# A change to a kernel

A Trainium2 kernel in raw Bass. Each change is traced through the code before it is run; then its result is given, and at the end why.

## The inputs

From the reference program:

~~~python
kernel_name = 'mk_seq_postln_d2_jaxref_r8_d93e1b'
~~~

The reference program's inputs, by name, type and shape:

~~~text
L0_attn_hidden_states: float32 [4, 256, 256]
L0_attn_Wq_a: float32 [256, 192]
L0_attn_q_norm_w: float32 [192]
L0_attn_Wq_b: float32 [192, 3072]
L0_attn_Wk_rope: float32 [256, 64]
L0_attn_Wkv_a: float32 [256, 64]
L0_attn_kv_norm_w: float32 [64]
L0_attn_Wkv_b: float32 [64, 4096]
L0_attn_Wo: float32 [2048, 256]
L0_ffn_gate_w: float32 [16, 256]
L0_ffn_gate_up_proj: float32 [16, 256, 256]
L0_ffn_down_proj: float32 [16, 128, 256]
L1_attn_Wq: float32 [256, 2048]
L1_attn_Wk: float32 [256, 512]
L1_attn_Wv: float32 [256, 512]
L1_attn_Wo: float32 [2048, 256]
L1_attn_bo: float32 [256]
L1_ffn_weight: float32 [256, 256]
L1_ffn_bias: float32 [256]
~~~

## The kernel

This version passes the check below. Parts that the changes do not touch are left out, as marked.

~~~python
from contextlib import ExitStack
import numpy as np
import concourse.bass as bass
from concourse import mybir
F32 = mybir.dt.float32
F32R = mybir.dt.float32r
BF16 = mybir.dt.bfloat16
ALU = mybir.AluOpType
ACT = mybir.ActivationFunctionType
AX_X = mybir.AxisListType.X
P = 128
B, T, D = 4, 256, 256
NT = B * T // P
KD = D // P
H = 16
PAIRS = H // 2
NOPE, ROPE, DV = 128, 64, 128
QL, KVL = 192, 64
KQ = QL // 2
DQ = 128
G = 4
E, FF = 16, 128
LN_EPS, RMS_EPS = 1e-5, 1e-6
NEG = -1e30
ROUTE_STEPS, FFN_STEPS, N_CONSTS = 21, 6, 9
HEAD = QL + 2 * KVL
PROJ = QL + KVL + ROPE
def shape_constants():
    pos = np.arange(T, dtype=np.float32)
    def angles(dim):
        inv = (np.float32(1.0) / np.float32(10000.0) ** (np.arange(0, dim, 2, dtype=np.float32) / np.float32(dim)))
        return (pos[:, None] * inv.astype(np.float32)[None, :]).astype(np.float32)
    a0, a1 = angles(ROPE), angles(DQ)
    c0, s0, c1, s1 = (f(a).astype(np.float32) for a in (a0, a1) for f in (np.cos, np.sin))
    one, zero = np.ones((T, KVL), np.float32), np.zeros((T, KVL), np.float32)
# ... lines 36 to 42 left out
    def parts(x):
        out, rest = [], x.astype(np.float32)
        for _ in range(3):
            hi = ((rest.view(np.uint32) + np.uint32(0x8000)) & np.uint32(0xFFFF0000)).view(np.float32)
            out.append(hi)
            rest = (rest - hi).astype(np.float32)
        return out
# ... lines 50 to 60 left out
def raw(ap):
    return ap.bitcast(F32)
def program(nc, a, out):
    with ExitStack() as ctx:
        build(nc, a, out, ctx)
def build(nc, a, out, ctx):
    def sb(name, shape, dt=F32, stack=ctx):
        return stack.enter_context(nc.sbuf_tensor(name, shape, dt))
    def sem(name):
        return ctx.enter_context(nc.semaphore(name))
    def sems(prefix, names):
        return dict(**{n: sem(f"{prefix}_{n}") for n in names.split()})
# ... lines 73 to 102 left out
    bank = ctx.enter_context(nc.psum_tensor("bank", [P, 8, 512], F32))
# ... lines 104 to 136 left out
    with ExitStack() as layer0:
        ctxT0 = sb("ctxT0", [P, PAIRS, B * T], F32, layer0)
    with ExitStack() as moe:
        wq1_raw = sb("wq1_raw", [P, KD, H * DQ], F32, moe)
# ... lines 141 to 168 left out
    def wo_raw_of(at):
        return wo_full if at["layer"] == 0 else wo1_raw
    def ctx_parts(layer, t):
        if layer == 0:
            return (ctx_hi1[:, 0:PAIRS], ctx_lo1[:, 0:PAIRS]) if t % 2 else (ctx_lo0[:, 0:PAIRS], ctx_lo0[:, PAIRS:H])
        if t % 2:
            return [x[:].rearrange("p k (h n) -> p (k h) n", n=P) for x in (latT_hi, latT_lo)]
        return ctx_hi0[:], ctx_lo0[:]
    ffn_w = probs[:].rearrange("p a h n -> p (a h n)")[:, 0:2 * D].rearrange("p (a n) -> p a n", a=2)
    ffn_bw = probsT[:].rearrange("p a h n -> p (a h n)")[:, 0:2 * D].rearrange("p (a n) -> p a n", a=2)
    comb_dram = nc.dram_tensor("comb_dram", (E, B * T), F32, kind="Internal").ap()
# ... lines 180 to 194 left out
    def attention(name, layer):
        names = ("w_hi_done w_lo_done q_done cos_done swap_done sin_done q_ready scores_done max_step max_ready "
                 "q_summed q_hi_done k_hi_done k_copied capped masked exp_done inv_ready probs_ready probsT_done "
                 "probsT_copied ctx_done ctx_norm ctxT_done "
                 "ctx_copied wo_hi_done wo_lo_done wo_lo_rest ctx_hi_done ctx_lo_done").split()
        return dict(layer=layer, **{n: sem(f"{name}_{n}") for n in names})
    at0, at1 = attention("a0", 0), attention("a1", 1)
    def scores_of(par):
        return bank[:, 2 * par:2 * par + 2, 0:3 * P]
    probsT_bank = bank[:, 4:6, 0:3 * P]
    CTX, QRY = 6, 7
    def pair_view(ap):
        return ap.rearrange("p (h t) -> p h t", h=2)
    def all_of(x, par):
        return x[:, 2 * par:2 * par + 2, :].rearrange("p a n -> p (a n)")[:, 0:6 * P]
    def keys_first(par):
        return probs[:, par, :, :].rearrange("p h n -> p (h n)")
    ctx_banks = bank[:, 4:6, 0:2 * (DV + 1)].rearrange("p h (t n) -> p h t n", t=2)
    def query_bank(p, b):
        return 4 + b if isinstance(p, int) and p == 0 and b < 2 else QRY
    def xT_bank(turn, b):
        return b if turn == 0 else 4 + b
    def perm_in(x, k, heads):
        return x[:, k, :].rearrange("p (h j e) -> p h e j", h=heads, e=2)
    def perm_out(x, k):
        return x[:, k, :].rearrange("p (h e j) -> p h e j", e=2, j=DQ // 2)
    def steps(eng, body):
        def pair(p, first, more):
            for b in range(B):
                body(p, b, 4 * p + b, (lambda k, b=b: not first or b >= k), True, more)
        pair(0, True, True)
        with eng.Fori(1, PAIRS - 1) as p:
            pair(p, False, True)
        pair(PAIRS - 1, False, False)
        for b in range(3):
            body(PAIRS, b, 4 * PAIRS + b, (lambda k, b=b: k > b), False, False)
    def ahead(p, b, more):
        if b == 0:
            return p, B - 1
        return (p + 1, b - 1) if more else None
    def forward(p, b, k):
        return (p, b + k) if b + k < B else (p + 1, b + k - B)
    def back(p, b, k):
        return (p, b - k) if b >= k else (p - 1, b - k + B)
    def three_pass(eng, dst, s_hi, s_lo, m_hi, m_lo, start, stop):
        eng.matmul(dst, s_hi, m_hi, start=start, stop=False, skip_group_check=True)
        eng.matmul(dst, s_hi, m_lo, start=False, stop=False, skip_group_check=True)
        return eng.matmul(dst, s_lo, m_hi, start=False, stop=stop, skip_group_check=True)
    def pe_transpose_x(eng, turn, b):
        if turn == 0:
            eng.wait_ge(x_in[b], 16)
            if b == 0:
                eng.wait_ge(ld["ident_in"], 16)
        else:
            eng.wait_ge(ln["x_new"], NT * (turn - 1) + 2 * b + 2)
        for k in range(KD):
            for j in range(2):
                mm = eng.transpose(bank[:, xT_bank(turn, b), k * T + j * P:k * T + j * P + P],
                                   x_tok[:, 2 * b + j, k * P:k * P + P], ident[:])
        mm.then_inc(ln["xT_done"], 1)
    def pe_project_out(eng, at):
        turn, parts = (0, PAIRS) if at["layer"] == 0 else (2, H)
        for t in range(NT):
            c_hi, c_lo = ctx_parts(at["layer"], t)
# ... lines 259 to 282 left out
    def pe_queries(eng, at, p, b):
# ... lines 284 to 286 left out
        if b == 0:
            eng.wait_ge(at["w_hi_done"], p + 1)
            eng.wait_ge(at["w_lo_done"], p + 1)
        if not (isinstance(p, int) and m < 3):
            eng.wait_ge(at["cos_done"], m)
            eng.wait_ge(at["swap_done"], m)
# ... lines 293 to 299 left out
    def pe_attention0(eng, at):
        def body(p, b, n, lag, own, more):
            if own:
                eng.wait_ge(at["q_ready"], n + 1)
                if lag(2):
                    eng.wait_ge(at["exp_done"], n - 1)
                for h in range(2):
                    dst = bank[:, 2 * (b % 2) + h, :]
                    q = qT[:, h, T * b:T * b + T]
                    eng.matmul(dst[:, 0:T], q[:, P:T], keysT[:, 0, T * b:T * b + T],
                               start=True, stop=False, skip_group_check=True)
                    eng.matmul(dst[:, T:T + P], q[:, 0:P], keysT[:, 0, T * b:T * b + P],
                               start=False, stop=False, skip_group_check=True)
                    mm = eng.matmul(dst[:, P:3 * P], ident_bf[:], mask_bf[:],
                                    start=False, stop=True, skip_group_check=True)
                mm.then_inc(at["scores_done"], 1)
            if own and ahead(p, b, more):
                pe_queries(eng, at, *ahead(p, b, more))
            if lag(1):
                eng.wait_ge(at["probs_ready"], n)
                if lag(2):
                    eng.wait_ge(at["probsT_copied"], n - 1)
                for h in range(2):
                    pr = probs[:, (b - 1) % 2, h, :]
                    dst = probsT_bank[:, h, :]
                    eng.transpose(dst[:, 0:P], pr[:, T:T + P], ident[:])
                    eng.transpose(dst[:, P:T], pr[:, 0:P], ident[:])
                    mm = eng.transpose(dst[:, T:T + P], pr[:, P:T], ident[:])
                mm.then_inc(at["probsT_done"], 1)
            if lag(2):
                b2 = (b - 2) % B
                eng.wait_ge(at["probsT_copied"], n - 1)
                if lag(3):
                    eng.wait_ge(at["ctx_copied"], n - 2)
                values = [key_tok[:, (2 * b2 + j + 4) % NT, 0:KVL] for j in range(2)]
                for h in range(2):
                    pt = probsT[:, b % 2, h, :]
                    dst = bank[64 * h:64 * h + 64, CTX, 0:T]
                    eng.matmul(dst, values[0], pt[:, 0:T], start=True, stop=False, skip_group_check=True)
                    mm = eng.matmul(dst[:, P:T], values[1], pt[:, T:T + P],
                                    start=False, stop=True, skip_group_check=True)
                mm.then_inc(at["ctx_done"], 1)
        steps(eng, body)
    def pe_attention1(eng, at):
        def body(p, b, n, lag, own, more):
            par = b % 2
            if own:
                eng.wait_ge(at["q_ready"], n + 1)
                eng.wait_ge(at["k_copied"], n + 1)
                if lag(2):
                    eng.wait_ge(at["capped"], n - 1)
                for tile in range(2):
                    dst = bank[:, 2 * par + tile, 0:(2 - tile) * T]
                    keys = slice(tile * P, tile * P + P)
                    queries = slice(T * b + tile * P, T * b + T)
                    three_pass(eng, dst, k_hi[:, par, keys], k_lo[:, par, keys], q_hi[:, :, queries],
                               q_lo[:, :, queries], True, False)
                    mm = eng.matmul(dst, alibi_keys[:, keys], alibi_queries[:, bass.ds(2 * p, 2), tile * P:T],
                                    start=False, stop=True, skip_group_check=True)
                mm.then_inc(at["scores_done"], 1)
            if own and ahead(p, b, more):
                pe_queries(eng, at, *ahead(p, b, more))
            if lag(1):
                if lag(2):
                    eng.wait_ge(at["ctx_norm"], n - 1)
            if lag(2):
                if lag(3):
                    eng.wait_ge(at["ctx_copied"], n - 2)
                if not lag(1):
                    eng.wait_ge(at["ctx_norm"], n - 1)
                for h in range(2):
                    for tile in range(2):
                        mm = eng.transpose(bank[:, CTX, h * T + tile * P:h * T + tile * P + P],
                                           ctx_tok[:, h, tile, :], ident[:])
                mm.then_inc(at["ctxT_done"], 1)
            if lag(1):
                eng.wait_ge(at["exp_done"], n)
                p1, b1 = back(p, b, 1)
                e = keys_first(1 - par)
                values = [v_tok[:, 2 * b1 + j, bass.ds(p1 // 2, 1), :].rearrange("p g n -> p (g n)")
                          for j in range(2)]
                for h in range(2):
                    dst = [bank[:, 4 + h, tile * (DV + 1):(tile + 1) * (DV + 1)] for tile in range(2)]
                    eng.matmul(dst[0], e[:, h * T:h * T + P], values[0], start=True, stop=True,
                               skip_group_check=True)
                    eng.matmul(dst[1], e[:, h * T + P:h * T + T], values[0], start=True, stop=False,
                               skip_group_check=True)
                    mm = eng.matmul(dst[1], e[:, 2 * T + h * P:2 * T + h * P + P], values[1], start=False,
                                    stop=True, skip_group_check=True)
                mm.then_inc(at["ctx_done"], 1)
        steps(eng, body)
    def pe_first_queries(eng, at):
        for b in range(B - 1):
            pe_queries(eng, at, 0, b)
    block = ctx.enter_context(nc.Block())
    @block.tensor
    def _(pe):
# ... lines 397 to 452 left out
        pe.wait_ge(su["fold_q_copied"], H)
        pe.wait_ge(su["fold_o_copied"], PAIRS)
        pe.wait_ge(ld["bf_in"], 32)
        pe_first_queries(pe, at0)
# ... lines 457 to 462 left out
        pe.wait_ge(mo["gate_lo"], 1)
        pe.wait_ge(at0["ctx_copied"], 4 * PAIRS)
        pe_project_out(pe, at0)
        for j in range(2):
# ... lines 467 to 475 left out
        def up(e, par, first, j, between=None):
            if j == 0:
                pe.wait_ge(mo["gu_hi"], e + 1)
                pe.wait_ge(mo["gu_lo"], e + 1)
            if not first:
                pe.wait_ge(mo["silu_done"], 2 * e + j - 1)
                pe.wait_ge(mo["weighted"], 2 * e + j - 1)
# ... lines 483 to 492 left out
        def down(e, par, last=False):
            pe.wait_ge(mo["dn_hi"], e + 1)
            pe.wait_ge(mo["dn_lo"], e + 1)
            for j in range(2):
                pe.wait_ge(mo["act_hi"], 2 * e + j + 1)
                pe.wait_ge(mo["act_lo"], 2 * e + j + 1)
                for t in range(4 * j, 4 * j + 4):
# ... lines 500 to 502 left out
                    if last and t % 2:
                        mm.then_inc(ln["y_done"], 2)
            if not last:
                mm.then_inc(mo["down_done"], 1)
        def p_transposed():
            pe.wait_ge(mo["sigmoid_done"], 2)
            for t in range(NT):
                mm = pe.transpose(bank[:, 2, t * E:t * E + E], p_rows[:, t * P:t * P + P], ident[0:E, 0:E])
            mm.then_inc(mo["p_done"], 1)
# ... lines 512 to 572 left out
        pe_attention1(pe, at1)
        pe.wait_ge(at1["ctx_copied"], 4 * PAIRS)
        pe.wait_ge(ld["wo1_in"], 16)
        pe_project_out(pe, at1)
        for t in range(NT):
            if t == 0:
                pe.wait_ge(ff["bw_hi"], 1)
                pe.wait_ge(ff["bw_lo"], 1)
            if t == 2:
                pe_transpose_x(pe, 3, 3)
            pe.wait_ge(ln["xT_hi_done"], 3 * B + t // 2 + 1)
            pe.wait_ge(ln["xT_lo_done"], 3 * B + t // 2 + 1)
            pe.wait_ge(ln["y_read"], 2 * NT + 4 + t + 1 if t < 4 else 3 * NT + t - 3)
            for k in range(KD):
                mm = three_pass(pe, bank[:, t % 4, 0:D],
                                xT_hi[:, k, t * P:t * P + P], xT_lo[:, k, t * P:t * P + P],
                                w_hi[:, k, 0:D], w_lo[:, k, 0:D], k == 0, k == KD - 1)
            mm.then_inc(ln["y_done"], 1)
    def act_split_x(act, turn, b):
        act.wait_ge(ln["xT_done"], B * turn + b + 1)
        act.activation(xT_hi[:, :, T * b:T * b + T],
                       bank[:, xT_bank(turn, b), :].rearrange("p (k t) -> p k t", k=KD),
                       ACT.Copy).then_inc(ln["xT_hi_done"], 1)
    def tiles_before(b):
        return ((0, 1, 2, 3), (4, 5), (6, 7), ())[b]
    def act_split_ctx(act, at, tiles):
        turn = 2 * at["layer"]
        ctxT = ctxT0 if at["layer"] == 0 else ctxT1
        for t in tiles:
            act.wait_ge(at["ctx_copied"], 4 * (PAIRS - 1) + t // 2 + 1)
            if t == 0 and at["layer"] == 1:
                act.wait_ge(at["k_copied"], 4 * PAIRS)
            if t == 1:
                act.wait_ge(at["ctx_done"], 4 * PAIRS)
            if t >= 2:
                act.wait_ge(ln["y_done"], NT * turn + t - 1)
            act.activation(ctx_parts(at["layer"], t)[0], ctxT[:, :, t * P:t * P + P],
                           ACT.Copy).then_inc(at["ctx_hi_done"], 1)
    def act_split_wo(act, at, b):
        n = (PAIRS if at["layer"] == 0 else H) // 4
        if b == 0:
            act.wait_ge(at["w_lo_done"], PAIRS)
            if at["layer"] == 1:
                act.wait_ge(ld["wo1_in"], 16)
        act.activation(wo_hi[:, n * b:n * b + n, :], wo_raw_of(at)[:, n * b:n * b + n, :],
                       ACT.Copy).then_inc(at["wo_hi_done"], 1)
    def act_layer_norm(act, turn, at=None):
        for b in range(B):
            if at:
                act_split_ctx(act, at, [t for t in tiles_before(b) if t >= 2])
            if turn == 2 and b == 0:
                act.wait_ge(ld["ffn_in"], 16)
                for o in range(2):
                    act.activation(ffn_bw[:, o, :], ffn_w[:, o, :], ACT.Abs,
                                   accum_out=square_sum[:, 0, o:o + 1]).then_inc(ff["abs_done"], 1)
            if turn == 2 and b == 3:
                act.wait_ge(ff["bwT_done"], 1)
                act.activation(w_hi[:, :, 0:D], bank[:, 7, :].rearrange("p (k o) -> p k o", k=KD),
                               ACT.Copy).then_inc(ff["bw_hi"], 1)
            if turn < 3 and b >= 1:
                act_split_x(act, turn + 1, b - 1)
            act.wait_ge(ln["var_ready"], B * turn + b + 1)
            act.activation(deviation[:, 0, 2 * b:2 * b + 2], var_eps[:, 0, 2 * b:2 * b + 2],
                           ACT.Sqrt).then_inc(ln["sqrt_done"], 1)
        if turn < 3:
            act_split_x(act, turn + 1, B - 1)
    def act_split_w(act, at, p):
        rows = KQ if at["layer"] == 0 else P
        if not (isinstance(p, int) and p == 0):
            act.wait_ge(at["q_done"], 4 * p)
        act.activation(w_hi[0:rows, :, 0:2 * P], wq_full[0:rows, :, bass.ds(2 * P * p, 2 * P)],
                       ACT.Copy).then_inc(at["w_hi_done"], 1)
    def act_swap(act, at, p, b):
        m = 4 * p + b
        if at["layer"] == 0:
            act.wait_ge(at["cos_done"], m + 1)
        else:
            act.wait_ge(at["q_done"], m + 1)
        if not (isinstance(p, int) and m < 2):
            act.wait_ge(at["q_ready"] if at["layer"] == 0 else at["q_summed"], m - 1)
        r0, rn = (64, 32) if at["layer"] == 0 else (0, 64)
        act.activation(swapped[r0:r0 + rn, b % 2, :], bank[r0 + rn:r0 + 2 * rn, query_bank(p, b), :], ACT.Copy)
        act.activation(swapped[r0 + rn:r0 + 2 * rn, b % 2, :], bank[r0:r0 + rn, query_bank(p, b), :],
                       ACT.Copy).then_inc(at["swap_done"], 1)
    def act_split_outputs(p, b, own, more, at):
        if own and not more and b >= 1:
            act_split_wo(nc.scalar, at, b - 1)
        if not own and b == 0:
            act_split_wo(nc.scalar, at, 3)
        if not own and b == 1:
            act_split_ctx(nc.scalar, at, (0,))
    def act_attention0(act, at):
        scale = (NOPE + ROPE) ** -0.5
        def body(p, b, n, lag, own, more):
            par = b % 2
            if own:
                act.wait_ge(at["max_ready"], n + 1)
                if lag(2):
                    act.wait_ge(at["probsT_done"], n - 1)
                for h in range(2):
                    for tile, c0, c1 in ((0, 0, T), (1, T, T + P)):
                        i = 2 * tile + h
                        ins = act.activation(probs[:, par, h, c0:c1], bank[:, 2 * par + h, c0:c1], ACT.Exp,
                                             bias=neg_max[:, par, i:i + 1], scale=scale,
                                             accum_out=row_sum[:, par, i:i + 1])
                ins.then_inc(at["exp_done"], 1)
                if b == 0 and more:
                    act_split_w(act, at, p + 1)
                if ahead(p, b, more):
                    act_swap(act, at, *ahead(p, b, more))
            if lag(1):
                act.wait_ge(at["probsT_done"], n)
                if lag(3):
                    act.wait_ge(at["ctx_done"], n - 2)
                act.activation(probsT[:, (b - 1) % 2, :, :], probsT_bank, ACT.Copy).then_inc(at["probsT_copied"], 1)
            act_split_outputs(p, b, own, more, at)
        steps(act, body)
    def act_query_hi(act, at, p, b):
        m = 4 * p + b
        act.wait_ge(at["q_summed"], m + 1)
        if not (isinstance(p, int) and p == 0):
            act.wait_ge(at["scores_done"], m - 3)
        act.activation(q_hi[:, :, T * b:T * b + T], pair_view(q_sum[:, b % 2, :]), ACT.Copy).then_inc(at["q_hi_done"], 1)
    def act_attention1(act, at):
        def body(p, b, n, lag, own, more):
            par = b % 2
            if own:
                act.wait_ge(at["scores_done"], n + 1)
                if lag(2):
                    act.wait_ge(at["ctx_done"], n - 1)
                act.activation(keys_first(par), all_of(bank, par), ACT.Tanh,
                               scale=DQ ** -0.5 / 30.0).then_inc(at["capped"], 1)
                if b < 2 or more:
                    act_query_hi(act, at, *forward(p, b, 2))
                if ahead(p, b, more):
                    act_swap(act, at, *ahead(p, b, more))
                if b == 0 and more:
                    act_split_w(act, at, p + 1)
                act.wait_ge(at["masked"], n + 1)
                act.activation(keys_first(par), keys_first(par), ACT.Exp, scale=30.0).then_inc(at["exp_done"], 1)
            if lag(2):
                p2, b2 = back(p, b, 2)
                act.wait_ge(at["ctxT_done"], n - 1)
                act.activation(ctxT1[:, bass.ds(2 * p2, 2), T * b2:T * b2 + T], pair_view(bank[:, CTX, :]),
                               ACT.Copy).then_inc(at["ctx_copied"], 1)
            act_split_outputs(p, b, own, more, at)
        steps(act, body)
    def act_first_queries(act, at):
        for b in range(B - 1):
            act_swap(act, at, 0, b)
            if at["layer"] == 1 and b >= 1:
                act_query_hi(act, at, 0, b - 1)
    @block.scalar
    def _(act):
        act.wait_ge(ld["wa_in"], 48)
        act.activation(w_hi[:, :, 0:PROJ], wa_raw[:], ACT.Copy).then_inc(su["wa_hi"], 1)
        for b in range(B):
            act_split_x(act, 0, b)
        for t in range(NT):
            act.wait_ge(su["proj_done"], t + 1)
            src = bank[:, (t + 4) % NT, :]
            act.activation(squares[:, t, :], src[:, 0:QL], ACT.Square,
                           accum_out=square_sum[:, 0, t:t + 1]).then_inc(su["sq_done"], 1)
            act.activation(key_sq[:, t, :], src[:, QL:QL + KVL], ACT.Square,
                           accum_out=square_sum[:, 1, t:t + 1]).then_inc(su["sq_done"], 1)
        act.wait_ge(su["rms_var"], 2)
        act.activation(deviation[:], var_eps[:], ACT.Sqrt).then_inc(su["rms_sqrt"], 1)
        for b in range(B):
            act.wait_ge(su["latT_done"], b + 1)
            act.activation(latT_hi[0:KQ, :, T * b:T * b + T], bank[0:KQ, b, :].rearrange("p (k t) -> p k t", k=2),
                           ACT.Copy).then_inc(su["latT_hi_done"], 1)
            act.activation(keysT[:, 0, T * b:T * b + T], bank[:, 4 + b, 0:T],
                           ACT.Copy).then_inc(su["keysT_copied"], 1)
        for h in range(H):
            if h == 8:
                act.wait_ge(su["rope_cols"], 2)
                act.wait_ge(su["fold_q_copied"], 2)
                act_split_w(act, at0, 0)
            act.wait_ge(su["headT_done"], h + 1)
            if h >= 4:
                act.wait_ge(su["fold_done"], h - 3)
            act.activation(headT[:, h % 4, :], bank[:, 4 + h % 4, 0:QL + 2 * KVL],
                           ACT.Copy).then_inc(su["headT_copied"], 1)
        act.wait_ge(su["fold_q_copied"], H)
        act_first_queries(act, at0)
        act_attention0(act, at0)
        act.wait_ge(mo["gateT_done"], 1)
        act.wait_ge(mo["gate_zero"], 2)
        act.activation(gate_hi[:, :, 0:E], bank[:, 4, 0:KD * E].rearrange("p (k e) -> p k e", k=KD),
                       ACT.Copy).then_inc(mo["gate_hi"], 1)
        def gate_up_hi(e, par, i, first):
            act.wait_ge(expert_in[par], 32 * (i + 1))
            if not first:
                act.wait_ge(mo["up_done"], 2 * e - 2)
            act.activation(w_hi[:, par, :], wgu_raw[:, par, :], ACT.Copy).then_inc(mo["gu_hi"], 1)
        def down_hi(e, par, first):
            if not first:
                act.wait_ge(mo["down_done"], e - 1)
            act.activation(wdn_hi[:, par, :], wdn_raw[:, par, :], ACT.Copy).then_inc(mo["dn_hi"], 1)
        def activations(e, par, first):
            for j in range(2):
                act.wait_ge(mo["up_done"], 2 * e + j + 1)
                if not first:
                    act.wait_ge(mo["act_lo"], 2 * e + j - 1)
                act.activation(silu[:, j, :], bank[:, 4 + 2 * j, :], ACT.Silu).then_inc(mo["silu_done"], 1)
            if first:
                act.wait_ge(mo["combT_done"], 1)
                act.activation(p_rows[:].rearrange("e (a n) -> e a n", a=2), bank[0:E, 0:2, :],
                               ACT.Copy).then_inc(mo["combT_copied"], 1)
            for j in range(2):
                act.wait_ge(mo["act"], 2 * e + j + 1)
                if j == 0 and not first:
                    act.wait_ge(mo["down_done"], e - 1)
                act.activation(latT_hi[:, par, 512 * j:512 * j + 512], silu[:, j, :],
                               ACT.Copy).then_inc(mo["act_hi"], 1)
        act_split_ctx(act, at0, (1,))
        act.wait_ge(at0["q_done"], 4 * PAIRS)
        gate_up_hi(0, 0, 0, True)
        down_hi(0, 0, True)
        gate_up_hi(1, 1, 0, True)
        down_hi(1, 1, True)
        act_layer_norm(act, 0, at0)
        for j in range(2):
            act.wait_ge(mo["logits_done"], j + 1)
            act.activation(p_rows[:, 512 * j:512 * j + 512], bank[0:E, j, :],
                           ACT.Sigmoid).then_inc(mo["sigmoid_done"], 1)
# ... lines 799 to 833 left out
    def dve_split_x(dve, turn, b):
        dve.wait_ge(ln["xT_hi_done"], B * turn + b + 1)
        sl = (slice(None), slice(None), slice(T * b, T * b + T))
        dve.tensor_tensor(xT_lo[sl], bank[:, xT_bank(turn, b), :].rearrange("p (k t) -> p k t", k=KD),
                          raw(xT_hi[sl]), ALU.subtract).then_inc(ln["xT_lo_done"], 1)
    def dve_binarise(dve):
        n_step = [0]
        def step(ins):
            n_step[0] += 1
            ins.then_inc(ff["step"], 1)
            dve.wait_ge(ff["step"], n_step[0])
# ... lines 845 to 853 left out
    def dve_split_ctx(dve, at, tiles):
        ctxT = ctxT0 if at["layer"] == 0 else ctxT1
        for t in tiles:
            c_hi, c_lo = ctx_parts(at["layer"], t)
            dve.wait_ge(at["ctx_hi_done"], t + 1)
            dve.tensor_tensor(c_lo, ctxT[:, :, t * P:t * P + P], raw(c_hi),
                              ALU.subtract).then_inc(at["ctx_lo_done"], 1)
    def split_wo_low(eng, at, quarter):
        n = (PAIRS if at["layer"] == 0 else H) // 4
        some = slice(n * quarter, n * quarter + n)
        eng.wait_ge(at["wo_hi_done"], quarter + 1)
        if at["layer"] == 1:
            eng.wait_ge(at["scores_done"], 4 * PAIRS)
        eng.tensor_tensor(wo_lo[:, some, :], wo_raw_of(at)[:, some, :], raw(wo_hi[:, some, :]),
                          ALU.subtract).then_inc(at["wo_lo_done"] if quarter < 2 else at["wo_lo_rest"], 1)
    def dve_layer_norm(dve, turn, y_of, at=None):
# ... lines 870 to 902 left out
    def y_tiles(b):
        return bank[:, 2 * (b % 2):2 * (b % 2) + 2, 0:D]
    def dve_split_w(dve, at, p):
        rows = KQ if at["layer"] == 0 else P
        dve.wait_ge(at["w_hi_done"], p + 1)
        dve.tensor_tensor(w_lo[0:rows, :, 0:2 * P], wq_full[0:rows, :, bass.ds(2 * P * p, 2 * P)],
                          raw(w_hi[0:rows, :, 0:2 * P]), ALU.subtract).then_inc(at["w_lo_done"], 1)
    def cos_rows(layer):
        return rope_cos[:, layer:layer + 1, :].broadcast_to([P, 2, T])
    def sin_rows(layer, r0):
        return rope_sin[r0:P, layer:layer + 1, :].broadcast_to([P - r0, 2, T])
    def dve_cos(dve, at, p, b):
        m = 4 * p + b
        if at["layer"] == 0:
            dve.wait_ge(at["q_done"], m + 1)
        else:
            dve.wait_ge(at["swap_done"], m + 1)
            if not (isinstance(p, int) and m < 2):
                dve.wait_ge(at["q_ready"], m - 1)
        dst = qT[:, :, T * b:T * b + T] if at["layer"] == 0 else pair_view(q_sum[:, b % 2, :])
        dve.tensor_tensor(dst, pair_view(bank[:, query_bank(p, b), :]), cos_rows(at["layer"]),
                          ALU.mult).then_inc(at["cos_done"], 1)
    def dve_rope_sum(dve, at, p, b):
        m = 4 * p + b
        dve.wait_ge(at["cos_done"], m + 1)
        dve.wait_ge(at["sin_done"], m + 1)
        dve.tensor_tensor(q_sum[:, b % 2, :], q_sum[:, b % 2, :], swapped[:, b % 2, :],
                          ALU.add).then_inc(at["q_summed"], 1)
    def dve_query_lo(dve, at, p, b):
        dve.wait_ge(at["q_hi_done"], 4 * p + b + 1)
        dve.tensor_tensor(q_lo[:, :, T * b:T * b + T], pair_view(q_sum[:, b % 2, :]),
                          raw(q_hi[:, :, T * b:T * b + T]), ALU.subtract).then_inc(at["q_ready"], 1)
    def dve_keys(dve, at, p, b):
        m = 4 * p + b
        keys = keysT[:, bass.ds(p // 2, 1), T * b:T * b + T].rearrange("p g n -> p (g n)")
        if not (isinstance(p, int) and m < 2):
            dve.wait_ge(at["scores_done"], m - 1)
        dve.tensor_copy(k_hi[:, b % 2, :], keys).then_inc(at["k_hi_done"], 1)
        dve.wait_ge(at["k_hi_done"], m + 1)
        dve.tensor_tensor(k_lo[:, b % 2, :], keys, raw(k_hi[:, b % 2, :]), ALU.subtract).then_inc(at["k_copied"], 1)
    def dve_attention0(dve, at):
        scale = (NOPE + ROPE) ** -0.5
        def normalise(m, par):
            dve.wait_ge(at["exp_done"], m + 1)
            dve.reciprocal(inv_sum[:, par, :], row_sum[:, par, :]).then_inc(at["inv_ready"], 1)
            dve.wait_ge(at["inv_ready"], m + 1)
            for h in range(2):
                for tile, c0, c1 in ((0, 0, T), (1, T, T + P)):
                    i = 2 * tile + h
                    ins = dve.tensor_scalar(probs[:, par, h, c0:c1], probs[:, par, h, c0:c1],
                                            inv_sum[:, par, i:i + 1], None, ALU.mult)
            ins.then_inc(at["probs_ready"], 1)
        def body(p, b, n, lag, own, more):
            par = b % 2
            if own:
                dve.wait_ge(at["scores_done"], n + 1)
                sc = scores_of(par)
                dve.tensor_reduce(row_max[:, par, 0:2], sc[:, :, 0:T], AX_X, ALU.max).then_inc(at["max_step"], 1)
                dve.tensor_reduce(row_max[:, par, 2:4], sc[:, :, T:T + P], AX_X, ALU.max).then_inc(at["max_step"], 1)
                dve.wait_ge(at["max_step"], 2 * n + 2)
                dve.tensor_scalar(neg_max[:, par, :], row_max[:, par, :], -scale, None,
                                  ALU.mult).then_inc(at["max_ready"], 1)
            if own and ahead(p, b, more):
                dve_cos(dve, at, *ahead(p, b, more))
            if b == 0 and more:
                dve_split_w(dve, at, p + 1)
            if own:
                normalise(n, par)
            if lag(2):
                p2, b2 = back(p, b, 2)
                dve.wait_ge(at["ctx_done"], n - 1)
                dve.tensor_copy(ctxT0[:, p2, T * b2:T * b2 + T], bank[:, CTX, 0:T]).then_inc(at["ctx_copied"], 1)
            if not own and b < 2:
                split_wo_low(dve, at, b)
            if not own and b == 2:
                dve_split_ctx(dve, at, (0,))
        steps(dve, body)
    def dve_attention1(dve, at):
        def body(p, b, n, lag, own, more):
            if own and (b < 3 or more):
                dve_keys(dve, at, *forward(p, b, 1))
            if own and (b < 2 or more):
                dve_query_lo(dve, at, *forward(p, b, 2))
            if own and ahead(p, b, more):
                dve_cos(dve, at, *ahead(p, b, more))
            if b == 0 and more:
                dve_split_w(dve, at, p + 1)
            if lag(1):
                dve.wait_ge(at["ctx_done"], n)
                if lag(2):
                    dve.wait_ge(at["ctxT_done"], n - 1)
                inv = inv_sum[:, b % 2, :].rearrange("p (h t) -> p h t", h=2)
                dve.reciprocal(inv, ctx_banks[:, :, :, DV]).then_inc(at["inv_ready"], 1)
                dve.wait_ge(at["inv_ready"], n)
                dve.tensor_tensor(ctx_tok[:], ctx_banks[:, :, :, 0:DV],
                                  inv.unsqueeze(3).broadcast_to([P, 2, 2, DV]), ALU.mult).then_inc(at["ctx_norm"], 1)
            if own and ahead(p, b, more):
                dve_rope_sum(dve, at, *ahead(p, b, more))
            if not own and b < 2:
                split_wo_low(dve, at, b)
            if not own and b == 2:
                dve_split_ctx(dve, at, (0,))
        steps(dve, body)
    def dve_first_queries(dve, at):
        for b in range(B - 1):
            dve_cos(dve, at, 0, b)
            if at["layer"] == 1:
                dve_rope_sum(dve, at, 0, b)
                if b == 0:
                    dve_keys(dve, at, 0, 0)
                if b >= 1:
                    dve_query_lo(dve, at, 0, b - 1)
    @block.vector
    def _(dve):
# ... lines 1017 to 1026 left out
        def table(x, c0, c1):
            return x[:, :, c0:c1].unsqueeze(1).broadcast_to([P, B, 2, c1 - c0])
# ... lines 1029 to 1072 left out
        def step(ins):
            n_step[0] += 1
            ins.then_inc(mo["step"], 1)
            dve.wait_ge(mo["step"], n_step[0])
        def wide(col):
            return best[:, col, :].unsqueeze(2).broadcast_to([P, NT, E])
# ... lines 1079 to 1090 left out
                                      ALU.mult).then_inc(mo["weighted"], 1)
            step(dve.tensor_reduce(best[:, 2 + i, :], p_tok[:], AX_X, ALU.max))
            step(dve.tensor_tensor(scratch[:], p_tok[:], wide(2 + i), ALU.is_equal))
            step(dve.tensor_tensor(scratch[:], scratch[:], ranks, ALU.mult))
            step(dve.tensor_reduce(best[:, 4, :], scratch[:], AX_X, ALU.max))
            step(dve.tensor_tensor(chosen[:, i, :, :], scratch[:], wide(4), ALU.is_equal))
            if i == 0:
                step(dve.scalar_tensor_tensor(out=p_tok[:], in0=chosen[:, 0, :, :], scalar=-2.0, in1=p_tok[:],
                                              op0=ALU.mult, op1=ALU.add))
        step(dve.tensor_tensor(best[:, 4, :], best[:, 2, :], best[:, 3, :], ALU.add))
        step(dve.reciprocal(best[:, 5, :], best[:, 4, :]))
        for i in range(2):
            step(dve.tensor_tensor(best[:, 2 + i, :], best[:, 2 + i, :], best[:, 5, :], ALU.mult))
            step(dve.tensor_tensor(chosen[:, i, :, :], chosen[:, i, :, :], wide(2 + i), ALU.mult))
        step(dve.tensor_tensor(chosen[:, 0, :, :], chosen[:, 0, :, :], chosen[:, 1, :, :], ALU.add))
        assert n_step[0] == ROUTE_STEPS
        def expert(e, par, i, first):
            dve.wait_ge(comb_in[par], 16 * (i + 1))
            for j in range(2):
                if isinstance(e, int) and e == 0:
                    dve.wait_ge(mo["weighted"], j + 1)
                    dve.tensor_tensor(silu[:, j, :], silu[:, j, :], comb_rows[:, 0, 512 * j:512 * j + 512],
                                      ALU.mult).then_inc(mo["act"], 1)
                    continue
                dve.wait_ge(mo["up_done"], 2 * e + j + 1)
                dve.tensor_tensor(weighted[:, j, :], bank[:, 5 + 2 * j, :], comb_rows[:, par, 512 * j:512 * j + 512],
                                  ALU.mult).then_inc(mo["weighted"], 1)
                dve.wait_ge(mo["silu_done"], 2 * e + j + 1)
                dve.wait_ge(mo["weighted"], 2 * e + j + 1)
                dve.tensor_tensor(silu[:, j, :], silu[:, j, :], weighted[:, j, :], ALU.mult).then_inc(mo["act"], 1)
            for j in range(2):
                dve.wait_ge(mo["act_hi"], 2 * e + j + 1)
                if not first:
                    dve.wait_ge(mo["down_done"], e - 1)
                c = slice(512 * j, 512 * j + 512)
                dve.tensor_tensor(latT_lo[:, par, c], silu[:, j, :], raw(latT_hi[:, par, c]),
                                  ALU.subtract).then_inc(mo["act_lo"], 1)
        expert(0, 0, 0, True)
        expert(1, 1, 0, True)
        with dve.Fori(1, E // 2) as i:
            for par in range(2):
                expert(2 * i + par, par, i, False)
        dve_layer_norm(dve, 1, lambda b: bank[:, b, :].rearrange("p (t n) -> p t n", t=2))
        for i in range(2 * G):
            j, g = i // G, i % G
            dst = pair_view(keysT[:, g, 512 * j:512 * j + 512])
            dve.wait_ge(kv["swap_done"], i + 1)
            dve.tensor_tensor(dst, pair_view(bank[:, i % 4, :]), cos_rows(1), ALU.mult).then_inc(kv["cos_done"], 1)
            dve.wait_ge(kv["sin_done"], i + 1)
            dve.wait_ge(kv["cos_done"], i + 1)
            dve.tensor_tensor(dst, dst, pair_view(swapped[:, i % 2, :]), ALU.add).then_inc(kv["k_ready"], 1)
        dve_split_w(dve, at1, 0)
        dve_first_queries(dve, at1)
        dve_attention1(dve, at1)
        dve_layer_norm(dve, 2, y_tiles, at1)
        dve_layer_norm(dve, 3, y_tiles)
    def pool_sin(pool, at, p, b):
        m = 4 * p + b
        r0 = 64 if at["layer"] == 0 else 0
        pool.wait_ge(at["swap_done"], m + 1)
        sw = pair_view(swapped[r0:P, b % 2, :])
        pool.tensor_tensor(sw, sw, sin_rows(at["layer"], r0), ALU.mult).then_inc(at["sin_done"], 1)
        if at["layer"] == 0:
            q = qT[r0:P, :, T * b:T * b + T]
            pool.wait_ge(at["cos_done"], m + 1)
            pool.wait_ge(at["sin_done"], m + 1)
            pool.tensor_tensor(q, q, sw, ALU.add).then_inc(at["q_ready"], 1)
    def pool_attention(pool, at):
        def body(p, b, n, lag, own, more):
            if own and at["layer"] == 1:
                pr = keys_first(b % 2)
                first = pair_view(pr[:, 0:2 * T])[:, :, 0:P]
                pool.wait_ge(at["capped"], n + 1)
                pool.tensor_tensor(first, first, maskT[:].rearrange("p (h n) -> p h n", h=2), ALU.add)
                pool.tensor_tensor(pr[:, 2 * T:3 * T], pr[:, 2 * T:3 * T], maskT[:], ALU.add).then_inc(at["masked"], 1)
            if own and ahead(p, b, more):
                pool_sin(pool, at, *ahead(p, b, more))
        for b in range(B - 1):
            pool_sin(pool, at, 0, b)
        steps(pool, body)
        for quarter in (2, 3):
            split_wo_low(pool, at, quarter)
    @block.gpsimd
    def _(pool):
        pool.dma_start(ident_bf[:], a["c_ident"]).then_inc(ld["bf_in"], 16)
        pool.dma_start(mask_bf[:], a["c_mask"]).then_inc(ld["bf_in"], 16)
        pool.dma_start(alibi_queries[:], a["c_alibi_queries"]).then_inc(ld["alibi_in"], 16)
        pool.dma_start(alibi_keys[:], a["c_alibi_keys"]).then_inc(ld["alibi_in"], 16)
        pool.wait_ge(ld["wqb_in"], 32)
        for k in range(2):
            src = wqb_raw[:, k, :].rearrange("p (h f) -> p h f", h=H)[:, :, NOPE:NOPE + ROPE]
            dst = wq_full[0:KQ, k, :].rearrange("p (h f) -> p h f", h=H)[:, :, KVL:P]
            pool.tensor_copy(dst, src).then_inc(su["rope_cols"], 1)
        pool.wait_ge(ld["consts_in"], 16 * N_CONSTS)
        pool.wait_ge(su["rope_cols"], 2)
        pool.wait_ge(su["fold_done"], H)
        pool.memset(raw(gate_hi[:]), 0.0).then_inc(mo["gate_zero"], 1)
        pool.memset(raw(gate_lo[:]), 0.0).then_inc(mo["gate_zero"], 1)
        pool.memset(zeros_bf[:], 0.0).then_inc(mo["zeros"], 1)
        pool.wait_ge(mo["gate_zero"], 2)
        pool.wait_ge(mo["zeros"], 1)
        pool_attention(pool, at0)
        def low(e, par):
            pool.wait_ge(mo["gu_hi"], e + 1)
            pool.tensor_tensor(w_lo[:, par, :], wgu_raw[:, par, :], raw(w_hi[:, par, :]),
                               ALU.subtract).then_inc(mo["gu_lo"], 1)
            pool.wait_ge(mo["dn_hi"], e + 1)
            pool.tensor_tensor(wdn_lo[:, par, :], wdn_raw[:, par, :], raw(wdn_hi[:, par, :]),
                               ALU.subtract).then_inc(mo["dn_lo"], 1)
        def order_queries(h):
            src = wq1_raw[:, :, bass.ds(h * DQ, DQ)].rearrange("p k (j e) -> p k e j", e=2)
            dst = wq_full[:, :, bass.ds(h * DQ, DQ)].rearrange("p k (e j) -> p k e j", e=2)
            for k in range(KD):
                ins = pool.tensor_copy(dst[:, k], src[:, k])
            ins.then_inc(kv["wq_perm"], 1)
        low(0, 0)
        low(1, 1)
        pool.wait_ge(ld["wq1_in"], 16)
        with pool.Fori(1, E // 2) as i:
            for par in range(2):
                low(2 * i + par, par)
                order_queries(2 * i + par)
        order_queries(0)
        order_queries(1)
        for k in range(KD):
            pool.wait_ge(kv["wk_hi"], k + 1)
            pool.tensor_tensor(perm_out(w_lo, k), perm_in(wk_raw, k, G), raw(perm_out(w_hi, k)),
                               ALU.subtract).then_inc(kv["wk_lo"], 1)
        pool.wait_ge(kv["wv_hi"], 1)
        pool.tensor_tensor(wv_lo, wv_raw[:], raw(wv_hi), ALU.subtract).then_inc(kv["wv_lo"], 1)
        pool.wait_ge(ln["y_done"], 2 * NT)
        pool.memset(v_tok[:, :, :, DV:DV + 1], 1.0).then_inc(kv["ones"], 1)
        for i in range(2 * G):
            pool.wait_ge(kv["swap_done"], i + 1)
            sw = pair_view(swapped[:, i % 2, :])
            pool.tensor_tensor(sw, sw, sin_rows(1, 0), ALU.mult).then_inc(kv["sin_done"], 1)
        pool_attention(pool, at1)
        def add_rows(turn, rows):
            for b in range(B):
                pool.wait_ge(ln["x_new"], NT * turn + 2 * b + 2)
                pool.wait_ge(ln["xT_done"], B * (turn + 1) + b + 1)
                xb = x_tok[:, 2 * b:2 * b + 2, :]
                pool.tensor_tensor(xb, xb, rows[:].unsqueeze(1).broadcast_to([P, 2, D]),
                                   ALU.add).then_inc(ln["rows_added"], 1)
        pool.wait_ge(ld["consts_in"], 16 * N_CONSTS)
        add_rows(1, bo_rows)
        add_rows(2, bias_rows)
    @block.sync
    def _(sp):
        sp.dma_start(ident[:], a["c_ident"]).then_inc(ld["ident_in"], 16)
        for b in range(B):
            sp.dma_start(x_tok[:, 2 * b:2 * b + 2, :], x_dram[:, 2 * b:2 * b + 2, :]).then_inc(x_in[b], 16)
            if b == 0:
                for name, c0, c1 in (("Wq_a", 0, QL), ("Wkv_a", QL, QL + KVL), ("Wk_rope", QL + KVL, PROJ)):
                    sp.dma_start(wa_raw[:, :, c0:c1],
                                 a[name].rearrange("(k p) n -> p k n", p=P)).then_inc(ld["wa_in"], 16)
        consts = [(maskT[:], a["c_maskT"]), (rope_cos[:], a["c_rope_cos"]), (rope_sin[:], a["c_rope_sin"]),
                  (key_cos[:], a["c_key_cos"]), (key_sin[:], a["c_key_sin"])]
        for dst, name in ((qn_rows, "q_norm_w"), (kvn_rows, "kv_norm_w"), (bo_rows, "bo"), (bias_rows, "ffn_bias")):
            consts.append((dst[:], a[name].partition_broadcast(P)))
        assert len(consts) == N_CONSTS
# ... lines 1252 to 1264 left out
        def load_expert(e, par):
            sp.dma_start(wgu_raw[:, par, :].rearrange("p (k f) -> p k f", k=KD),
                         gate_up[:, e, :, :]).then_inc(expert_in[par], 16)
            sp.dma_start(wdn_raw[:, par, :], down_w[:, e, :]).then_inc(expert_in[par], 16)
        def load_comb(e, par):
            sp.dma_start(comb_rows[:, par, :], comb_dram[e, :].partition_broadcast(P)).then_inc(comb_in[par], 16)
# ... lines 1271 to 1281 left out
        with sp.Fori(1, E // 2) as i:
            for par in range(2):
# ... lines 1284 to 1292 left out
                sp.dma_start(comb_rows[:, par, :],
                             comb_dram[bass.ds(e, 1), :].rearrange("e n -> (e n)").partition_broadcast(P))\
                  .then_inc(comb_in[par], 16)
        sp.wait_ge(at1["q_done"], 4 * PAIRS)
        sp.dma_start(wo1_raw[:], a["Wo1"].rearrange("(h p) n -> p h n", p=P)).then_inc(ld["wo1_in"], 16)
        sp.wait_ge(at1["ctx_done"], 4 * PAIRS)
        sp.dma_start(ffn_w, a["ffn_w"].rearrange("(o p) n -> p o n", p=P)).then_inc(ld["ffn_in"], 16)
        for b in range(B):
# ... lines 1301 to 1303 left out
_NAMES = dict(
# ... lines 1305 to 1309 left out
def kernel(**inputs):
    import concourse.bacc as bacc
    from concourse.bass_utils import run_bass_kernel_spmd
    nc = bacc.Bacc("TRN2", target_bir_lowering=False, num_devices=1)
    arrays = {f"in_{k}": np.ascontiguousarray(inputs[name]) for k, name in _NAMES.items()}
    arrays.update({f"in_{k}": v for k, v in shape_constants().items()})
    aps = {k[3:]: nc.dram_tensor(k, v.shape, mybir.dt.from_np(v.dtype), kind="ExternalInput").ap()
           for k, v in arrays.items()}
    out = nc.dram_tensor("out_0", (B, T, D), F32, kind="ExternalOutput").ap()
    program(nc, aps, out)
    return run_bass_kernel_spmd(nc, [arrays], core_ids=[0]).results[0]["out_0"]
~~~

## The check

Each version is built for the chip and then run in the instruction-level simulator with its race detector on. The run must end, and the outputs must be finite and agree with the reference within bounds. A version can fail by a data race, a semaphore race, a deadlock, NaN or inf, wrong values, a read of memory that it has not written, or a refusal by the build. The simulator fills memory that was never written with NaN and refuses most reads of bytes that still belong to an earlier tile.

## Change 1, to the kernel above

~~~diff
--- before.py
+++ after.py
@@ -654,8 +654,8 @@
         act.activation(swapped[r0:r0 + rn, b % 2, :], bank[r0 + rn:r0 + 2 * rn, query_bank(p, b), :], ACT.Copy)
         act.activation(swapped[r0 + rn:r0 + 2 * rn, b % 2, :], bank[r0:r0 + rn, query_bank(p, b), :],
                        ACT.Copy).then_inc(at["swap_done"], 1)
-    def act_split_outputs(p, b, own, more, at):
-        if own and not more and b >= 1:
+    def act_split_outputs(b, own, at):
+        if own and b >= 1:
             act_split_wo(nc.scalar, at, b - 1)
         if not own and b == 0:
             act_split_wo(nc.scalar, at, 3)
@@ -666,6 +666,8 @@
         def body(p, b, n, lag, own, more):
             par = b % 2
             if own:
+                if not more:
+                    act_split_outputs(b, own, at)
                 act.wait_ge(at["max_ready"], n + 1)
                 if lag(2):
                     act.wait_ge(at["probsT_done"], n - 1)
@@ -685,7 +687,8 @@
                 if lag(3):
                     act.wait_ge(at["ctx_done"], n - 2)
                 act.activation(probsT[:, (b - 1) % 2, :, :], probsT_bank, ACT.Copy).then_inc(at["probsT_copied"], 1)
-            act_split_outputs(p, b, own, more, at)
+            if not own:
+                act_split_outputs(b, own, at)
         steps(act, body)
     def act_query_hi(act, at, p, b):
         m = 4 * p + b
@@ -708,6 +711,8 @@
                     act_swap(act, at, *ahead(p, b, more))
                 if b == 0 and more:
                     act_split_w(act, at, p + 1)
+                if not more:
+                    act_split_outputs(b, own, at)
                 act.wait_ge(at["masked"], n + 1)
                 act.activation(keys_first(par), keys_first(par), ACT.Exp, scale=30.0).then_inc(at["exp_done"], 1)
             if lag(2):
@@ -715,7 +720,8 @@
                 act.wait_ge(at["ctxT_done"], n - 1)
                 act.activation(ctxT1[:, bass.ds(2 * p2, 2), T * b2:T * b2 + T], pair_view(bank[:, CTX, :]),
                                ACT.Copy).then_inc(at["ctx_copied"], 1)
-            act_split_outputs(p, b, own, more, at)
+            if not own:
+                act_split_outputs(b, own, at)
         steps(act, body)
     def act_first_queries(act, at):
         for b in range(B - 1):
@@ -1168,6 +1174,7 @@
         for b in range(B - 1):
             pool_sin(pool, at, 0, b)
         steps(pool, body)
+        pool.wait_ge(at["q_ready"], 4 * PAIRS)
         for quarter in (2, 3):
             split_wo_low(pool, at, quarter)
     @block.gpsimd
~~~

### Trace

1. The diff, in order.
- `act_split_outputs(b, own, at)` loses `p` and `more`; the guard becomes `own and b >= 1`.
- `act_attention0`: in the last pair the call moves ahead of `act.wait_ge(at["max_ready"], n + 1)`. It touches `wo_hi`, `wo_raw_of(at)`, `wo_hi_done`.
- `act_attention0`, end of body: the call stays only for `not own`.
- `act_attention1`: in the last pair the call sits between `act_split_w` and `act.wait_ge(at["masked"], n + 1)`.
- `act_attention1`, end of body: only `not own`.
- `pool_attention`: `pool.wait_ge(at["q_ready"], 4 * PAIRS)` comes before `split_wo_low` of quarters 2 and 3.

2. Are all four quarters still issued exactly once? `steps` passes `more` true for pairs 0 to 6 and false for pair 7. In pair 7, b=0 emits nothing and b=1, 2, 3 emit quarters 0, 1, 2 through `if not more`. The tail has own false: b=0 emits quarter 3, b=1 emits `act_split_ctx(..., (0,))`, b=2 nothing. `wo_hi_done` reaches 4 in the old order. All four call sites match the new signature, and the flags are Python values even inside `Fori`. Closed.

3. Can ACT stall at its new place in layer 0? At n=29 quarter 0 waits `w_lo_done` >= 8. `dve_split_w(dve, at, p + 1)` runs with `b == 0 and more`, last at p=6, which is n=24. It needs `w_hi_done` 8, issued by ACT in its own n=24 body. Nothing there needs ACT beyond n=28, so the wait is met. Quarters 1 and 2 have no wait of their own.

4. Can ACT stall in layer 1? At n=29 quarter 0 also waits `wo1_in` >= 16. The sync queue issues that load after `sp.wait_ge(at1["q_done"], 4 * PAIRS)`. The last query, m=31, is `ahead(7, 0, False)` = (7, 3), issued by PE in body n=28 before PE's scores for n=29. ACT passes `scores_done` >= 30 before reaching the new place, so PE has already issued that query. The load therefore does not depend on the stalled ACT instruction. Pool needs `capped` 30, incremented earlier in the ACT body; DVE's `dve_query_lo` for (7, 3) needs `q_hi_done` 32, issued by `act_query_hi(forward(7, 1, 2))`, also before the new place. No cycle.

5. Is the new Pool wait reachable? In layer 0, `q_ready` is incremented by `pool_sin`: three calls before `steps`, then one per `ahead`. Pairs 0 to 6 give 4 each and pair 7 gives 1, so 3 + 28 + 1 = 32. The wait follows all of them on Pool's queue, and those need only `swap_done` and `cos_done`, which ACT and DVE supply by n=28. In layer 1, `dve_first_queries` gives 2 and the body gives 28 plus 2 in pair 7, so 32. The value is the total, so no later increment can satisfy it wrongly. No deadlock or semaphore race.

6. Does `wo_hi` land earlier on bytes still in use? Its storage is in omitted lines. The printed guard is `w_lo_done` >= PAIRS, which ends the DVE reads of `wq_full`; ACT's own last `act_split_w` read precedes it, and its increment is what DVE waited on. The guard travels with the instruction. Also, `act_swap` for (7, 3), at n=28 in layer 0, waits `cos_done` 32, hence `q_done` 32: the query operands are finished before quarter 0. In layer 1 `wo1_in` implies `q_done` 32 as well. Both orders therefore carry over.

7. Did the old position give Pool an order that is now missing? In layer 0 `wo_hi_done` >= 3 used to follow ACT's `max_ready` 32, hence `scores_done` 32. Now quarter 2 is issued after body n=30 only, which gives `scores_done` 31. The score matmuls of n=31 may still read `qT` columns 768 to 1023 and `keysT[:, 0, 768:1024]` while Pool writes `wo_lo[:, 4:6, :]`. Is `wo_lo` on those bytes in layer 0? The declaration is left out. The code does add `eng.wait_ge(at["scores_done"], 4 * PAIRS)` for layer 1 only, so score operands are guarded where layer 1 needs it; layer 0 has no printed overlap.

8. What then does the `q_ready` wait restore? In layer 0, Pool's last add into `qT` and its multiply into `swapped` were formerly complete before quarter 2, through scores 32. The Trainium skill's GPSIMD page states that consecutive Pool instructions are not ordered across cores, so the semaphore wait supplies that completion again. `q_ready` 32 also implies `cos_done` 32 and `sin_done` 32. Quarter 3 still follows `wo_hi_done` 4, which comes after `probsT_done` 32. DVE's quarters 0 and 1 stay in its tail bodies, after its own `scores_done` 32 wait.

9. Layer 1, Pool: quarter 2 may now be ready before exp of n=31, but `scores_done` 32 is still waited on explicitly. An overlap of `wo_lo` with `probs`, which the later mask, exp and context matmuls use, would matter; no printed line shows that. The inserted ACT Copy touches neither `probs` nor a PSUM bank, so the mask and exp order by `capped` and `masked` holds.

10. Data and operands. Each split reads the same slice of `wo_full` or `wo1_raw`. In layer 1 the load is waited on at quarter 0, covering 1 to 3 on ACT's queue; DVE and Pool read the raw weights after `wo_hi_done`, which transitively follows the load. Dtypes and engines are unchanged. `pe_project_out` is partly left out and is not judged.

11. Weighing: counts, waits and layer 1 order close. The riskiest access is Pool's layer 0 quarter 2 against the n=31 score matmuls. The `q_ready` wait closes the Pool writes and the layer 1 guard closes that layer; a hidden layer 0 overlap of `wo_lo` remains the only doubt. The forecast is a pass.

Verdict before the run: it passes the check (chance of passing: 74 in 100).

### Result

The version passed the check.

## Why change 1 passed

A near version failed with a data race:

~~~text
RaceCondition: Serialization hazard (Pool instruction with Q7 core 0 reading SBUF partitions 64-79 then Pool instruction with Q7 core 4 reading SBUF partitions 64-79): the earlier instruction is Pool instruction #78 and engine Pool is only synchronized with Pool instructions through #77 when the current instruction issues; two Q7 cores both reading, or both writing, the same 16 SBUF partitions at the same time can corrupt data and hang the Pool engine (seen on trn2 hardware). Make the Pool engine wait for the earlier instruction's completion before it issues the current one.
Earlier instruction:
[cut]
~~~

From that version to this one:

~~~diff
--- before.py
+++ after.py
@@ -1175,4 +1175,5 @@
             pool_sin(pool, at, 0, b)
         steps(pool, body)
+        pool.wait_ge(at["q_ready"], 4 * PAIRS)
         for quarter in (2, 3):
             split_wo_low(pool, at, quarter)
~~~

The weak place is Pool's step from the last layer 0 `pool_sin` to `split_wo_low` quarter 2. With `r0 = 64`, `pool_sin` reads operands that start at partition 64, so core 0 handles 64-79. `split_wo_low` slices only the second dimension, so its operands start at partition 0, and there core 4 handles 64-79.

Before the change, quarter 2 of `wo_hi` was issued at the end of ACT's n=31 body, after `max_ready` 32. That implied `scores_done` 32 and PE's `q_ready` 32, so Pool's wait on `wo_hi_done` 3 covered its own last add. Now the call precedes the n=31 `max_ready` wait. ACT has only `max_ready` 31 behind it, so only `q_ready` 31 is implied.

`pool.wait_ge(at["q_ready"], 4 * PAIRS)` restores the order: 3 + 28 + 1 = 32 increments, the last from the final add. The near version differs by that line alone. Its message names core 0 then core 4 reading 64-79, with Pool synchronized only through #77. The earlier instruction, #78, is likely that add, since the add itself waits on `sin_done`, and the later one likely quarter 2. The rule is the message's; the GPSIMD page adds that consecutive Pool instructions do not order the cores. That the chip itself runs clean is not run.

The trace in hindsight. The forecast was right. Step 8 decided it: it saw that the completion formerly came "through scores 32" and that the new wait supplies it again. It missed the precise hazard, two different cores on partitions 64-79 because one operand starts at 64, and step 11 ranked quarter 2 against the n=31 score matmuls as riskiest instead.

Step 5 is false in "need only `swap_done` and `cos_done`": the layer 0 add also waits on `sin_done`, which Pool's own multiply increments, so reachability stands.

Steps 6, 7 and 9 leaned on storage in left-out lines. The pass settles in the simulator that no race was reported on the possible `wo_lo` overlap of step 7.

To carry over. When a producer's signal is moved earlier, check which earlier Pool instruction the consumer's wait used to cover; if Pool operands then start at different partitions, such as 64 and 0, different cores may touch the same 16 partitions and Pool needs a wait on its own completion.
